# A change to a kernel

A Trainium2 kernel in raw Bass. Each change is traced through the code before it is run; then its result is given, and at the end why.

## The inputs

From the reference program:

~~~python
kernel_name = 'mk_recurrent_d1_jaxref_r4_85f685'
_drawn_inputs = setup_inputs
def setup_inputs(seed: int=0):
    np.random.seed(seed)
    _w = jnp.asarray
    def _L0_attn_setup():
        import jax, jax.numpy as jnp
        import numpy as np
        B, S, D, H = (2, 512, 512, 16)
        HD = D // H
        NEG = jnp.float32(-1000000000.0)
        key = jax.random.key(seed)
        ks = jax.random.split(key, 6)
        slopes = np.array([2 ** (-8.0 * (i + 1) / H) for i in range(H)], dtype=np.float32)
        return {'hidden_states': jax.random.normal(ks[0], (B, S, D), jnp.float32), 'qkv_w': jax.random.normal(ks[1], (3 * D, D), jnp.float32) * (1.0 / np.sqrt(D)), 'qkv_b': jax.random.normal(ks[2], (3 * D,), jnp.float32) * 0.01, 'out_w': jax.random.normal(ks[3], (D, D), jnp.float32) * (1.0 / np.sqrt(D)), 'out_b': jax.random.normal(ks[4], (D,), jnp.float32) * 0.01, 'alibi_slopes': jnp.asarray(slopes)}
    _L0_attn_in = _L0_attn_setup()
    def _L0_ffn_setup():
        import jax, jax.numpy as jnp
        import numpy as np
        B, S, H, E, K, I = (2, 256, 512, 32, 8, 192)
        key = jax.random.key(seed)
        ks = jax.random.split(key, 5)
        scaled = lambda k, shp, fan: jax.random.normal(k, shp, jnp.float32) * fan ** (-0.5)
        return {'hidden_states': jax.random.normal(ks[0], (B, S, H), jnp.float32), 'router_w': scaled(ks[1], (E, H), H), 'w_gate': scaled(ks[2], (E, H, I), H), 'w_up': scaled(ks[3], (E, H, I), H), 'w_down': scaled(ks[4], (E, I, H), I)}
    _L0_ffn_in = _L0_ffn_setup()
    _d = {'L0_attn_hidden_states': _L0_attn_in['hidden_states'], 'L0_attn_qkv_w': _L0_attn_in['qkv_w'], 'L0_attn_qkv_b': _L0_attn_in['qkv_b'], 'L0_attn_out_w': _L0_attn_in['out_w'], 'L0_attn_out_b': _L0_attn_in['out_b'], 'L0_attn_alibi_slopes': _L0_attn_in['alibi_slopes'], 'L0_ffn_router_w': _L0_ffn_in['router_w'], 'L0_ffn_w_gate': _L0_ffn_in['w_gate'], 'L0_ffn_w_up': _L0_ffn_in['w_up'], 'L0_ffn_w_down': _L0_ffn_in['w_down']}
    _x0 = _d['L0_attn_hidden_states']
    _d['L0_attn_hidden_states'] = jax.random.normal(jax.random.fold_in(jax.random.key(seed), 1), (2, 1024, 512), dtype=_x0.dtype)
    del _x0
    return _d
def setup_inputs(seed=0):
    import zlib
    import numpy as np
    out = dict(_drawn_inputs(seed))
    spreads = {}
    factors = {'L0_attn_qkv_b': 40.9, 'L0_attn_out_b': 44.5}
    for name, (base, spread) in spreads.items():
        noise = np.random.default_rng([zlib.crc32(name.encode()), seed]).standard_normal(out[name].shape)
        drawn = base * np.exp(spread * noise) if base else spread * noise
        out[name] = jnp.asarray(drawn.astype(out[name].dtype))
    for name, factor in factors.items():
        out[name] = (out[name] * factor).astype(out[name].dtype)
    return out
~~~

## The kernel

This version passes the check below. Parts that the changes do not touch are left out, as marked.

~~~python
from contextlib import ExitStack
import concourse.bass as bass
from concourse import mybir
ALU = mybir.AluOpType
ACT = mybir.ActivationFunctionType
AX_X = mybir.AxisListType.X
F32 = mybir.dt.float32
F16 = mybir.dt.float16
SX = 16.0
SW = 64.0
UNSCALE = 1.0 / (SX * SW)
SPROB = 4096.0
def attention_times_moe_kernel(nc, x, qkv_w, qkv_b, out_w, out_b, slopes, router_w, w_gate, w_up, w_down, out):
    B, S, D = x.shape
    H = slopes.shape[0]
    HD = D // H
    E, _, I = w_gate.shape
    P = 128
    T = B * S
    NT = T // P
    C = D // P
    QT = S // P
    RQ = 3 * D // P
    RO = D // P
    NTOK = 512
    TG = T // NTOK
    SUB = NTOK // P
    IA, IB = P, I - P
    EPS = 1e-5
    SS = SX * SX
    SCRATCH = 12320
# ... lines 32 to 36 left out
    qk_dram = nc.dram_tensor("qk_parts", [2, 2 * D, T], F16, kind="Internal").ap()
    o_dram = nc.dram_tensor("o_sums", [D, T], F32, kind="Internal").ap()
    den_dram = nc.dram_tensor("o_dens", [H, T], F32, kind="Internal").ap()
    rden_dram = nc.dram_tensor("o_rdens", [H, T], F32, kind="Internal").ap()
    with ExitStack() as ctx:
        def sb(name, shape, dt=F32):
            return ctx.enter_context(nc.sbuf_tensor(name, shape, dt))
        def sem(name):
            return ctx.enter_context(nc.semaphore(name))
        bank = ctx.enter_context(nc.psum_tensor("bank", [P, 8, 512], F32))
# ... lines 47 to 69 left out
        NR = H * T // P
# ... lines 71 to 79 left out
        def carve(at, shape, dt=F32):
            n = 1
            for d in shape[1:]:
                n *= d
            words = n if dt == F32 else n // 2
            v = scratch[:, at:at + words]
            if dt != F32:
                v = v.bitcast(dt)
            if len(shape) == 3:
                v = v.rearrange("p (a b) -> p a b", a=shape[1])
            return v, at + words
# ... lines 91 to 103 left out
        at = 0
        qs, ks, pr, alibi = [], [], [], []
        for i in range(2):
            v, at = carve(at, [P, S], F16); qs.append(v)
            v, at = carve(at, [P, S], F16); ks.append(v)
        tb, at = carve(at, [P, S], F16)
        for i in range(2):
            v, at = carve(at, [P, S]); pr.append(v)
        for i in range(2):
            v, at = carve(at, [P, S]); alibi.append(v)
        rel, at = carve(at, [P, S])
        o_sb, v_cur, p_hl = [], [], []
        for i in range(2):
            v, at = carve(at, [P, S]); o_sb.append(v)
        for i in range(2):
            v, at = carve(at, [P, QT, 2 * HD + 1], F16); v_cur.append(v)
            v, at = carve(at, [P, S], F16)
            w, at = carve(at, [P, S], F16); p_hl.append([v, w])
        assert at <= SCRATCH, at
        at = 0
# ... lines 124 to 173 left out
        qk_hi = sem("qk_hi")
        qk_st = [sem(f"qk_st{i}") for i in range(4)]
        logits_ok = sem("logits_ok")
        ev_act = sem("ev_act")
        rch = sem("rch")
        consts_ok = sem("consts_ok")
        kb_ok = sem("kb_ok")
        dch = sem("dch")
        pch = sem("pch")
        kch = sem("kch")
        qk_in = [sem(f"qk_in{i}") for i in range(2)]
        slope_rel = sem("slope_rel")
        alibi_ok = sem("alibi_ok")
        s_full = sem("s_full")
        scores_seen = sem("scores_seen")
        slope_seen = sem("slope_seen")
        maxima_seen = sem("maxima_seen")
        s_free = sem("s_free")
        rows_ok = sem("rows_ok")
        rows_t = sem("rows_t")
        rows_in = sem("rows_in")
        st_full = sem("st_full")
        p_ok = sem("p_ok")
        pv_done = sem("pv_done")
        o_out = sem("o_out")
        v_hi = sem("v_hi")
        v_ok = sem("v_ok")
        v_one = sem("v_one")
        ph_ok = sem("ph_ok")
        plo_ok = sem("plo_ok")
        p_seen = sem("p_seen")
        o_lo = sem("o_lo")
        o_st = [sem(f"o_st{i}") for i in range(2)]
        ot_ld = sem("ot_ld")
        den_ld = sem("den_ld")
        rden_ok = sem("rden_ok")
        rden_st = sem("rden_st")
        wraw_ld = sem("wraw_ld")
        w16_hi = sem("w16_hi")
        w16_lo = sem("w16_lo")
        gu_full = [sem(f"gu_full{i}") for i in range(3)]
        tanh_ok = sem("tanh_ok")
        aA_ok = sem("aA_ok")
        aB_ok = sem("aB_ok")
        hf_ok = sem("hf_ok")
        h_hi = sem("h_hi")
        hA_lo = sem("hA_lo")
        hB_lo = sem("hB_lo")
        y_full = sem("y_full")
        y_free = sem("y_free")
        acc_zero = sem("acc_zero")
        rb_ld = [sem(f"rb_ld{i}") for i in range(2)]
        rb_seen = sem("rb_seen")
        on_ok = sem("on_ok")
        ot_hi = sem("ot_hi")
        ot_lo = sem("ot_lo")
        s_out = sem("s_out")
        th_ok = sem("th_ok")
        fin_ok = sem("fin_ok")
        xr_ld = [sem(f"xr_ld{i}") for i in range(2)]
        out_st = [sem(f"out_st{i}") for i in range(2)]
        block = ctx.enter_context(nc.Block())
        NI_W = RQ + RO
        NI_R = NI_W + 1
        NI = NI_R + NT
        NPROJ = 8 * TG
        HEADS = B * H
        PAIR = [(hh, b) for hh in range(2) for b in range(B)]
        NL = len(PAIR)
        AUG = 3 * HD
        KR = AUG + 3 * QT
        @block.sync
        def _(sp):
            for s in range(TG):
                sp.sem_inc(qk_st[s], 16)
            for s in range(2):
                sp.sem_inc(out_st[s], 16)
                sp.sem_inc(o_st[s], 32)
            for i in range(4):
                sp.dma_start(o_all[:, 4 * i:4 * i + 4, :], x_t[:, 4 * i:4 * i + 4, :]).then_inc(x_ld[i], 16)
            sp.dma_start(qk_bias[:, :], qkv_b[0:2 * D].rearrange("(r p) -> p r", p=P),
                         allow_slow_non_contiguous=True).then_inc(const_ld[0], 16)
            sp.dma_start(v_bias[:, :], qkv_b[2 * D:3 * D].partition_broadcast(P)).then_inc(const_ld[1], 16)
            sp.dma_start(o_bias[:, :], out_b.partition_broadcast(P)).then_inc(const_ld[2], 16)
# ... lines 258 to 278 left out
            def load_head(row, b):
                tok = slice(b * S, (b + 1) * S)
                for k, j in enumerate((0, 0, 1)):
                    sp.dma_start(qs[b][HD * k:HD * (k + 1), :],
                                 qk_dram[j, bass.ds(row, HD), tok]).then_inc(qk_in[b], 16)
                for k, j in enumerate((0, 1, 0)):
                    sp.dma_start(ks[b][HD * k:HD * (k + 1), :],
                                 qk_dram[j, bass.ds(row + D, HD), tok]).then_inc(qk_in[b], 16)
            def store_head(h, b):
                tok = slice(b * S, (b + 1) * S)
                sp.wait_ge(o_out, h * 2 + (b + 2))
                sp.dma_start(o_dram[bass.ds(h * HD, HD), tok], o_sb[b][0:HD, :]).then_inc(o_st[b], 16)
                sp.dma_start(den_dram[bass.ds(h, 1), tok], o_sb[b][2 * HD:2 * HD + 1, :]).then_inc(o_st[b], 16)
# ... lines 292 to 320 left out
            def load_rden(g):
                for s in range(2):
                    sp.wait_ge(on_ok, g * 2 + (s + 1))
                    for q in range(P // HD):
                        rows = rden_dram.rearrange("(c q) t -> q c t", c=C)[q:q + 1, :, bass.ds((g * 2 + s) * P, P)]\
                            .broadcast_to([HD, C, P])
                        sp.dma_start(rb[s][q * HD:(q + 1) * HD, :, :], rows).then_inc(rb_ld[s], 16)
            load_rden(0)
            sp.wait_ge(y_free, 4 + E * NT)
            def output_dma(g, tail):
                for s in range(2):
                    sp.wait_ge(fin_ok, g * 2 + 2)
                    sp.dma_start(xr[s], x_t[:, bass.ds(g * 2 + s, 1), :].rearrange("p t d -> p (t d)")).then_inc(xr_ld[s], 16)
                if not tail:
                    load_rden(g + 1)
                for s in range(2):
                    sp.wait_ge(fin_ok, g * 2 + (s + 3))
                    sp.dma_start(out_t[:, bass.ds(g * 2 + s, 1), :].rearrange("p t d -> p (t d)"), fin[s]).then_inc(out_st[s], 16)
# ... lines 339 to 344 left out
        def _(pe):
# ... lines 346 to 350 left out
            def turn(src, rows, n_bank):
                view = bank[:, n_bank, :].rearrange("p (c q) -> p c q", c=C)
                for c in range(C):
                    last = pe.transpose(view[:, c, 0:rows], src[0:rows, c * P:(c + 1) * P], ident[0:rows, 0:rows])
                return last.then_inc(tp_full, 1)
# ... lines 356 to 372 left out
            pe.wait_ge(tp_lo, NI + 2)
            def three(o, aT, b, first=True, last=True, **kw):
                for k, (i, j) in enumerate(((0, 0), (0, 1), (1, 0))):
                    ins = pe.matmul(o, aT(i), b(j), start=first and k == 0, stop=last and k == 2, **kw)
                return ins
# ... lines 378 to 415 left out
            def shift_rows(n):
                pe.wait_ge(rows_ok, n + 1)
                t = bank[:, 0, :].bitcast(F16)
                for i in range(QT):
                    ins = pe.transpose(t[0:3 * QT, i * P:(i + 1) * P],
                                       rows16[:, i, :, :].rearrange("p j r -> p (j r)"), identh[:, :])
                ins.then_inc(rows_t, 1)
            def scores_t(n, b, j):
                if j == 0:
                    pe.wait_ge(rows_in, n + 2)
                pe.wait_ge(p_ok, n * QT + (j + 1))
                queries = S - j * P
                for a in range(0, queries, 512):
# ... lines 429 to 435 left out
            def values(n, l, j):
# ... lines 437 to 440 left out
                for part in range(2):
                    for half in range(2):
                        a, z = max(j * P, half * 512), (half + 1) * 512
                        if a < z:
                            ins = pe.matmul(bank[0:2 * HD + 1, 6 + half, a - half * 512:512], v_cur[l % 2][:, j, :],
                                            p_hl[j % 2][part][:, a - j * P:z - j * P], start=(j == 0 and part == 0),
                                            stop=(j == 4 * half + 3 and part == 1))
                ins.then_inc(pv_done, 1)
            def four_heads(g, tail):
                for l, (hh, b) in enumerate(PAIR):
                    n = g * NL + l
                    more = not (tail and l == NL - 1)
                    l1 = (l + 1) % NL
                    nb = PAIR[l1][1]
                    nh = g * 2 + (hh + b)
                    for j in range(2, QT):
                        if more and j < 2 + QT // 2:
                            for k in (2 * j - 4, 2 * j - 3):
                                scores((n + 1, nh), nb, k)
                        scores_t(n, b, j)
                        values(n, l, j - 2)
                    if more:
                        shift_rows(n + 1)
                    values(n, l, QT - 2)
                    if more:
                        scores_t(n + 1, nb, 0)
                    values(n, l, QT - 1)
                    if more:
                        scores_t(n + 1, nb, 1)
# ... lines 470 to 476 left out
            with pe.Fori(0, H // 2 - 1) as g:
                four_heads(g, False)
            four_heads(H // 2 - 1, True)
            pe.wait_ge(o_out, HEADS + 1)
            def gate_up(e, es, tg, n):
                if tg == 0:
                    pe.wait_ge(w16_lo, e + 2)
                for m in range(3):
                    if n is not FIRST:
                        pe.wait_ge(aA_ok, n) if m == 0 else pe.wait_ge(hf_ok, n * 2 + m)
                    for c in range(C):
                        ins = three(bank[:, m, :], lambda i: wgu16[es][i][:, c, m, :],
                                    lambda j: xT[j][:, c, SUB * tg:SUB * (tg + 1), :].rearrange("p t q -> p (t q)"),
                                    c == 0, c == C - 1)
                    ins.then_inc(gu_full[m], 1)
            def down(es, n, k):
                pe.wait_ge(hA_lo, n + 2)
                pe.wait_ge(hB_lo, n + 1)
                for s in range(SUB):
                    cols = slice(s * P, (s + 1) * P)
                    pe.wait_ge(y_free, n * 4 + (s + 1))
                    y = bank[:, 3 + s, :]
                    three(y, lambda i: hA[k][i][:, cols], lambda j: wda16[es][j], True, False)
                    pe.matmul(y, hB[k][:, cols], wdb16[es][0], start=False, stop=False)
                    pe.matmul(y, hB[k][0:IB, cols], wdb16[es][1][0:IB, :], start=False, stop=True)\
                        .then_inc(y_full, 1)
            def expert_pair(g, tail):
                for s in range(8):
                    if s < 7:
                        gate_up(g * 2 + (s + 1) // 4, (s + 1) // 4, (s + 1) % 4, g * 8 + (s + 1))
                    elif not tail:
                        gate_up(g * 2 + 2, 0, 0, g * 8 + 8)
                    down(s // 4, g * 8 + s, s % 2)
            FIRST = None
            gate_up(0, 0, 0, FIRST)
            with pe.Fori(0, E // 2 - 1) as g:
                expert_pair(g, False)
            expert_pair(E // 2 - 1, True)
            pe.wait_ge(y_free, 4 + E * NT)
            with pe.Fori(0, NT // 2) as g:
# ... lines 517 to 525 left out
        def _(act):
            act.sem_inc(rows_in, 1)
            act.sem_inc(p_ok, 2)
            act.wait_ge(var_ok, 1)
            act.activation(small[:, 0, :], small[:, 1, :], ACT.Sqrt).then_inc(std_ok, 1)
            def bank4(n):
                return bank[:, n, :].rearrange("p (c q) -> p c q", c=C)
            with act.Fori(0, (RQ + RO) // 4) as g:
                for s in range(4):
                    act.wait_ge(tp_full, g * 4 + (s + 1))
                    act.activation(wT[0][:, :, bass.ds(g * 4 + s, 1), :].rearrange("p c r q -> p c (r q)"),
                                   bank4(s % 2), ACT.Copy, scale=SW).then_inc(tp_hi, 1)
            act.wait_ge(tp_full, NI_R)
            act.activation(rT[0][:, :, :], bank4(0)[:, :, 0:E], ACT.Copy, scale=SW).then_inc(tp_hi, 1)
            with act.Fori(0, NT // 2) as g:
                for s in range(2):
                    act.wait_ge(tp_full, g * 2 + (NI_R + s + 1))
                    act.activation(xT[0][:, :, bass.ds(g * 2 + s, 1), :].rearrange("p c t q -> p c (t q)"),
                                   bank4((1 + s) % 2), ACT.Copy, scale=SX).then_inc(tp_hi, 1)
            with act.Fori(0, 8) as r:
                for s in range(TG):
                    act.wait_ge(proj_free, r * 4 + (s + 5))
                    act.wait_ge(qk_st[s], r * 32 + 16)
                    act.activation(qk_p[0][s], qk_f[s], ACT.Copy).then_inc(qk_hi, 1)
            act.wait_ge(rstd_ok, 2)
            act.activation(rl, rr, ACT.Exp).then_inc(ev_act, 1)
            def head_bias(h, hh):
                act.activation(alibi[hh], rel, ACT.Copy, scale=slope[:, bass.ds(h, 1)]).then_inc(slope_rel, 1)
            def rows_under_q(n, b):
                act.wait_ge(rows_t, n + 2)
                act.activation(qs[b][AUG:KR, :], bank[0:3 * QT, 0, :].bitcast(F16), ACT.Copy).then_inc(rows_in, 1)
            def lay_values(h, l):
                b = PAIR[l][1]
                act.activation(v_cur[l % 2][:, :, 0:HD], v_sb[:, b * QT:(b + 1) * QT, bass.ds(h, 1), 0:HD]
                               .rearrange("p j h d -> p j (h d)"), ACT.Copy, scale=SX).then_inc(v_hi, 1)
            def softmax(n, l, j):
                act.wait_ge(st_full, n * QT + (j + 1))
                act.wait_ge(plo_ok, n * QT + (j + 1))
                act.activation(pr[j % 2][:, 0:S - j * P],
                               bank[:, 2 + 2 * (j % 2):4 + 2 * (j % 2), :].rearrange("p a k -> p (a k)")[:, 0:S - j * P],
                               ACT.Exp, scale=1.0 / SS, bias=k_bias4[:, l:l + 1]).then_inc(p_ok, 1)
            def take_lo(n, h, b):
                act.wait_ge(pv_done, n * QT + (QT + 2))
                act.wait_ge(o_st[b], h * 32 + 32)
                act.activation(o_sb[b][0:2 * HD + 1, :],
                               bank[0:2 * HD + 1, 6:8, :].rearrange("p a k -> p (a k)"), ACT.Copy).then_inc(o_lo, 1)
            def four_heads(g, tail):
                for l, (hh, b) in enumerate(PAIR):
                    n = g * NL + l
                    more = not (tail and l == NL - 1)
                    l1 = (l + 1) % NL
                    nh = g * 2 + (hh + b)
                    for j in range(2, QT):
                        if j == 4 and more:
                            lay_values(nh, l1)
                        softmax(n, l, j)
                    if b == 0 and not tail:
                        act.wait_ge(s_free, n * QT + (2 * QT + 1))
                        act.sem_inc(maxima_seen, 1)
                        head_bias(g * 2 + (hh + 2), hh)
                    if more:
                        rows_under_q(n + 1, PAIR[l1][1])
                        softmax(n + 1, l1, 0)
                    take_lo(n, g * 2 + hh, b)
                    if more:
                        softmax(n + 1, l1, 1)
            act.wait_ge(kb_ok, 2)
            act.wait_ge(alibi_ok, 1)
            for hh in range(2):
                head_bias(hh, hh)
            act.wait_ge(proj_free, NPROJ + NT + 4)
            lay_values(0, 0)
            rows_under_q(0, 0)
            for j in range(2):
                softmax(0, 0, j)
            with act.Fori(0, H // 2 - 1) as g:
                four_heads(g, False)
            four_heads(H // 2 - 1, True)
            def split_hi(e, es, freed):
                act.wait_ge(wraw_ld, e * 80 + 80)
                if freed is not None:
                    act.wait_ge(y_full, freed)
                w = wgu16[es][0]
                act.activation(w[:, :, 0, :], wg_raw[0][:, :, 0:IA], ACT.Copy, scale=SW)
                act.activation(w[:, :, 1, :], wu_raw[0][:, :, 0:IA], ACT.Copy, scale=SW)
                act.activation(w[:, :, 2, 0:IB], wg_raw[0][:, :, IA:I], ACT.Copy, scale=SW)
                act.activation(w[:, :, 2, IB:P], wu_raw[0][:, :, IA:I], ACT.Copy, scale=SW)
                act.activation(wda16[es][0], wda_raw[0], ACT.Copy, scale=SW)
                act.activation(wdb16[es][0], wdb_raw[0], ACT.Copy, scale=SW).then_inc(w16_hi, 1)
            def hidden_act(n, k, used):
                act.wait_ge(gu_full[0], n + 1)
                act.wait_ge(hf_ok, n * 2 + 2)
                act.activation(tA, bank[:, 0, :], ACT.Tanh, scale=0.5 * UNSCALE).then_inc(tanh_ok, 1)
                act.wait_ge(gu_full[2], n + 1)
                act.activation(tB[0:IB, :], bank[0:IB, 2, :], ACT.Tanh, scale=0.5 * UNSCALE).then_inc(tanh_ok, 1)
                act.wait_ge(y_full, used)
                act.wait_ge(hf_ok, n * 2 + 3)
                act.activation(hA[k][0], h_f[:, 0, :], ACT.Copy).then_inc(h_hi, 1)
                act.wait_ge(hf_ok, n * 2 + 4)
                act.activation(hB[k][0:IB, :], h_f[0:IB, 1, :], ACT.Copy).then_inc(h_hi, 1)
            def pair_act(g, tail):
                for s in range(8):
                    hidden_act(g * 8 + s, s % 2, g * 32 + (4 * s + 4))
                    if s == 0:
                        split_hi(g * 2 + 1, 1, g * 32 + 8)
                    if s == 4 and not tail:
                        split_hi(g * 2 + 2, 0, g * 32 + 24)
            split_hi(0, 0, None)
            with act.Fori(0, E // 2 - 1) as g:
                pair_act(g, False)
            pair_act(E // 2 - 1, True)
            with act.Fori(0, NT // 2) as g:
                for s in range(2):
                    act.wait_ge(on_ok, g * 2 + (s + 3))
                    act.wait_ge(s_out, g * 2 + 2)
                    act.activation(oT[s][0], on[s], ACT.Copy, scale=SX).then_inc(ot_hi, 1)
                for s in range(2):
                    act.wait_ge(fin_ok, g * 2 + 2)
                    act.activation(th[s], acc[:, bass.ds(g * 2 + s, 1), :].rearrange("p t d -> p (t d)"),
                                   ACT.Tanh, scale=0.5).then_inc(th_ok, 1)
        @block.vector
        def _(dve):
            dve.sem_inc(tp_lo, 2)
            dve.sem_inc(plo_ok, 2)
            dve.sem_inc(proj_free, 4)
            dve.sem_inc(s_free, 1)
            dve.sem_inc(o_out, 1)
            dve.sem_inc(y_free, 4)
            dve.sem_inc(hf_ok, 2)
            dve.sem_inc(ot_lo, 2)
            dve.sem_inc(w16_lo, 1)
            dve.sem_inc(fin_ok, 2)
            def bank4(n):
                return bank[:, n, :].rearrange("p (c q) -> p c q", c=C)
# ... lines 660 to 668 left out
            dve.wait_ge(dch, 2)
            dve.tensor_scalar(small[:, 1, :], mvs[:, :, 1], EPS, None, ALU.add).then_inc(var_ok, 1)
            dve.wait_ge(std_ok, 1)
            dve.reciprocal(rstd[:, :], small[:, 0, :]).then_inc(dch, 1)
            dve.wait_ge(dch, 3)
            dve.wait_ge(const_ld[3], 16)
            dve.tensor_copy(slope1[:, :], slope[:, :])
            dve.tensor_scalar(slope[:, :], slope[:, :], SS, None, ALU.mult).then_inc(rstd_ok, 1)
            dve.wait_ge(kb_ok, 1)
            dve.wait_ge(rstd_ok, 1)
            dve.tensor_tensor(k_bias[:, :], k_bias[:, :], slope1[:, :], ALU.mult).then_inc(kb_ok, 1)
            dve.memset(qk_scale[:, 0:4], UNSCALE * SX * HD ** -0.5)
            dve.memset(qk_scale[:, 4:8], UNSCALE * SX)
            dve.wait_ge(const_ld[0], 16)
            dve.tensor_scalar(qk_bias[:, 0:4], qk_bias[:, 0:4], SX * HD ** -0.5, None, ALU.mult)
            dve.tensor_scalar(qk_bias[:, 4:8], qk_bias[:, 4:8], SX, None, ALU.mult).then_inc(dch, 1)
            dve.wait_ge(dch, 4)
            with dve.Fori(0, (RQ + RO) // 4) as g:
                for s in range(4):
                    hi, lo = (wT[i][:, :, bass.ds(g * 4 + s, 1), :].rearrange("p c r q -> p c (r q)") for i in range(2))
                    dve.wait_ge(tp_hi, g * 4 + (s + 1))
                    dve.scalar_tensor_tensor(out=lo, in0=bank4(s % 2), scalar=SW, in1=hi,
                                             op0=ALU.mult, op1=ALU.subtract).then_inc(tp_lo, 1)
            dve.wait_ge(tp_hi, NI_R)
            dve.scalar_tensor_tensor(out=rT[1][:, :, :], in0=bank4(0)[:, :, 0:E], scalar=SW, in1=rT[0][:, :, :],
                                     op0=ALU.mult, op1=ALU.subtract).then_inc(tp_lo, 1)
            def normalise(t, s):
                dve.wait_ge(tp_full, t + (NI_R - 1))
                dve.tensor_scalar(xn[s], o_all[:, bass.ds(t, 1), :].rearrange("p t d -> p (t d)"),
                                  mvs[:, bass.ds(t, 1), 0:1].rearrange("p t d -> p (t d)"), rstd[:, bass.ds(t, 1)],
                                  ALU.subtract, ALU.mult).then_inc(xn_ok, 1)
            def x_lo(t, s):
                hi, lo = (xT[i][:, :, bass.ds(t, 1), :].rearrange("p c t q -> p c (t q)") for i in range(2))
                dve.wait_ge(tp_hi, t + (NI_R + 1))
                dve.scalar_tensor_tensor(out=lo, in0=bank4((1 + s) % 2), scalar=SX, in1=hi,
                                         op0=ALU.mult, op1=ALU.subtract).then_inc(tp_lo, 1)
            normalise(0, 0)
            with dve.Fori(0, NT // 2 - 1) as g:
# ... lines 707 to 712 left out
            with dve.Fori(0, 8) as r:
                for s in range(TG):
                    dve.wait_ge(proj_full, r * 4 + (s + 1))
                    dve.wait_ge(qkf_free, r * 4 + (s + 1))
                    dve.tensor_scalar(qk_f[s], bank[:, s, :], qk_scale[:, bass.ds(r, 1)], qk_bias[:, bass.ds(r, 1)],
                                      ALU.mult, ALU.add).then_inc(proj_free, 1)
            dve.wait_ge(const_ld[1], 16)
            with dve.Fori(0, NT // 4) as g:
                for s in range(4):
                    dve.wait_ge(proj_full, g * 4 + (NPROJ + s + 1))
                    dve.scalar_tensor_tensor(
                        out=v_sb[:, bass.ds(g * 4 + s, 1), :, 0:HD].rearrange("p t h d -> p (t h) d"),
                        in0=bank[:, s, :].rearrange("p (h d) -> p h d", h=H), scalar=UNSCALE,
                        in1=v_bias[:, :].rearrange("p (h d) -> p h d", h=H),
                        op0=ALU.mult, op1=ALU.add).then_inc(proj_free, 1)
            dve.wait_ge(logits_ok, 1)
            lg = bank[:, 4, :].rearrange("p (t e) -> p t e", e=E)
            dve.tensor_scalar(rl, lg, UNSCALE, None, ALU.mult).then_inc(dch, 1)
            dve.wait_ge(dch, 5)
            dve.tensor_reduce(small[:, 2, :], rl, AX_X, ALU.max).then_inc(dch, 1)
# ... lines 733 to 743 left out
            dve.wait_ge(dch, 8)
            dve.tensor_scalar(small[:, 2, :], small[:, 3, :], 1.0 / UNSCALE, None, ALU.mult).then_inc(dch, 1)
            dve.tensor_tensor(rr, rl, rr, ALU.subtract).then_inc(dch, 1)
            dve.wait_ge(dch, 10)
            dve.reciprocal(small[:, 3, :], small[:, 2, :]).then_inc(dch, 1)
            dve.wait_ge(dch, 11)
            dve.tensor_tensor(route[:, :, :], rr, small[:, 3, :].unsqueeze(2).broadcast_to([P, NT, E]), ALU.mult)\
                .then_inc(rstd_ok, 1)
            def row_max(n, k, hh):
                i = QT - 1 - k
                keys = (i + 1) * P
                if k == 0:
                    dve.wait_ge(alibi_ok, n[1] + 2)
                dve.wait_ge(s_full, n[0] * QT + (k + 1))
                dve.sem_inc(scores_seen, 1)
                dve.tensor_tensor_reduce(tb[:, 0:keys], bank[:, 0:2, :].rearrange("p a k -> p (a k)")[:, 0:keys],
                                         alibi[hh][:, S - keys:S], -1.0 / SS, 3.0e38, ALU.add, ALU.min,
                                         mn[:, i:i + 1]).then_inc(s_free, 1)
            def make_rows(n, h, l):
                dve.wait_ge(s_free, n * QT + (QT + 1))
                dve.wait_ge(rows_t, n + 1)
                dve.tensor_scalar(k_bias4[:, l:l + 1], k_bias[:, bass.ds(h, 1)], 1.0, None, ALU.mult)
                dve.scalar_tensor_tensor(out=rows_f[:, :, :], in0=q_off[:, :, :], scalar=slope1[:, bass.ds(h, 1)],
                                         in1=mn[:, :].unsqueeze(2).broadcast_to([P, QT, QT]),
                                         op0=ALU.mult, op1=ALU.add).then_inc(rch, 1)
                dve.wait_ge(rch, n * 4 + 1)
                dve.tensor_copy(rows16[:, :, :, 0], rows_f[:, :, :]).then_inc(rch, 1)
                dve.wait_ge(rch, n * 4 + 2)
                dve.tensor_tensor(rows_f[:, :, :], rows_f[:, :, :], rows16[:, :, :, 0], ALU.subtract).then_inc(rch, 1)
                dve.wait_ge(rch, n * 4 + 3)
                dve.tensor_copy(rows16[:, :, :, 1], rows_f[:, :, :]).then_inc(rch, 1)
                dve.wait_ge(rch, n * 4 + 4)
                dve.tensor_tensor(rows16[:, :, :, 2], rows_f[:, :, :], rows16[:, :, :, 1], ALU.subtract)\
                    .then_inc(rows_ok, 1)
            def p_lo(n, j):
                dve.wait_ge(ph_ok, n * QT + (j + 1))
                dve.scalar_tensor_tensor(out=p_hl[j % 2][1][:, 0:S - j * P], in0=pr[j % 2][:, 0:S - j * P],
                                         scalar=SPROB, in1=p_hl[j % 2][0][:, 0:S - j * P],
                                         op0=ALU.mult, op1=ALU.subtract).then_inc(plo_ok, 1)
            def values_lo(n, h, l):
                b = PAIR[l][1]
                dve.wait_ge(v_hi, n + 1)
                dve.scalar_tensor_tensor(out=v_cur[l % 2][:, :, HD:2 * HD],
                                         in0=v_sb[:, b * QT:(b + 1) * QT, bass.ds(h, 1), 0:HD]
                                         .rearrange("p j h d -> p j (h d)"), scalar=SX,
                                         in1=v_cur[l % 2][:, :, 0:HD], op0=ALU.mult, op1=ALU.subtract)\
                    .then_inc(v_ok, 1)
            def take_output(n, b):
                dve.wait_ge(o_lo, n + 1)
                dve.tensor_tensor(o_sb[b][0:HD, :], bank[0:HD, 6:8, :].rearrange("p a k -> p (a k)"),
                                  o_sb[b][HD:2 * HD, :], ALU.add).then_inc(o_out, 1)
            def four_heads(g, tail):
                for l, (hh, b) in enumerate(PAIR):
                    n = g * NL + l
                    more = not (tail and l == NL - 1)
                    l1 = (l + 1) % NL
                    nh = g * 2 + (hh + b)
                    for j in range(2, QT):
                        if more and j < 2 + QT // 2:
                            for k in (2 * j - 4, 2 * j - 3):
                                row_max((n + 1, nh), k, PAIR[l1][0])
                        if more and j == 6:
                            make_rows(n + 1, nh, l1)
                            values_lo(n + 1, nh, l1)
                        p_lo(n, j)
                    if more:
                        p_lo(n + 1, 0)
                    take_output(n, b)
                    if more:
                        p_lo(n + 1, 1)
            dve.wait_ge(kb_ok, 2)
            for k in range(QT):
                row_max((0, 0), k, 0)
            make_rows(0, 0, 0)
            values_lo(0, 0, 0)
            for j in range(2):
                p_lo(0, j)
            with dve.Fori(0, H // 2 - 1) as g:
                four_heads(g, False)
            four_heads(H // 2 - 1, True)
            def split_lo(e, es):
                dve.wait_ge(w16_hi, e + 1)
                hi, lo = wgu16[es]
                for d, raw, h_ in ((lo[:, :, 0, :], wg_raw[0][:, :, 0:IA], hi[:, :, 0, :]),
                                   (lo[:, :, 1, :], wu_raw[0][:, :, 0:IA], hi[:, :, 1, :]),
                                   (lo[:, :, 2, 0:IB], wg_raw[0][:, :, IA:I], hi[:, :, 2, 0:IB]),
                                   (lo[:, :, 2, IB:P], wu_raw[0][:, :, IA:I], hi[:, :, 2, IB:P]),
                                   (wda16[es][1], wda_raw[0], wda16[es][0]),
                                   (wdb16[es][1][0:IB, :], wdb_raw[0][0:IB, :], wdb16[es][0][0:IB, :])):
                    ins = dve.scalar_tensor_tensor(out=d, in0=raw, scalar=SW, in1=h_,
                                                   op0=ALU.mult, op1=ALU.subtract)
                ins.then_inc(w16_lo, 1)
            def hidden(n):
                dve.wait_ge(tanh_ok, n * 2 + 1)
                dve.scalar_tensor_tensor(out=aA, in0=tA, scalar=1.0, in1=bank[:, 0, :],
                                         op0=ALU.add, op1=ALU.mult).then_inc(aA_ok, 1)
                dve.wait_ge(tanh_ok, n * 2 + 2)
                dve.scalar_tensor_tensor(out=aB[0:IB, :], in0=tB[0:IB, :], scalar=1.0, in1=bank[0:IB, 2, :],
                                         op0=ALU.add, op1=ALU.mult).then_inc(aB_ok, 1)
                dve.wait_ge(gu_full[1], n + 1)
                dve.wait_ge(aA_ok, n + 1)
                dve.wait_ge(hA_lo, n + 1)
                s = 0.5 * UNSCALE * UNSCALE * SX
                dve.scalar_tensor_tensor(out=h_f[:, 0, :], in0=bank[:, 1, :], scalar=s, in1=aA,
                                         op0=ALU.mult, op1=ALU.mult).then_inc(hf_ok, 1)
                dve.wait_ge(aB_ok, n + 1)
                dve.scalar_tensor_tensor(out=h_f[0:IB, 1, :], in0=bank[IB:P, 2, :], scalar=s, in1=aB[0:IB, :],
                                         op0=ALU.mult, op1=ALU.mult).then_inc(hf_ok, 1)
            def hidden_lo(n, k):
                dve.wait_ge(h_hi, n * 2 + 2)
                dve.tensor_tensor(hB[k][IB:P, :], h_f[0:IB, 1, :], hB[k][0:IB, :], ALU.subtract).then_inc(hB_lo, 1)
            def combine(e, tg, n):
                for s in range(SUB):
                    t = tg * SUB + s
                    dve.wait_ge(y_full, n * 4 + (s + 9))
                    dve.scalar_tensor_tensor(out=acc[:, t, :], in0=bank[:, 3 + s, :],
                                             scalar=route[:, t, bass.ds(e, 1)] if not isinstance(e, int)
                                             else route[:, t, e:e + 1],
                                             in1=acc[:, t, :], op0=ALU.mult, op1=ALU.add).then_inc(y_free, 1)
            def pair_dve(g, tail):
                for s in range(8):
                    if s < 7 or not tail:
                        hidden(g * 8 + (s + 1))
                    if s == 0:
                        split_lo(g * 2 + 1, 1)
                    if s == 4 and not tail:
                        split_lo(g * 2 + 2, 0)
                    combine(g * 2 + s // 4, s % 4, g * 8 + s)
                    if s < 7 or not tail:
                        hidden_lo(g * 8 + (s + 1), (s + 1) % 2)
            dve.wait_ge(den_ld, 16)
# ... lines 875 to 879 left out
            with dve.Fori(0, E // 2 - 1) as g:
                pair_dve(g, False)
            pair_dve(E // 2 - 1, True)
            dve.wait_ge(const_ld[2], 16)
            DB = 11
            with dve.Fori(0, NT // 2) as g:
                for s in range(2):
                    dve.wait_ge(ot_hi, g * 2 + (s + 1))
                    dve.scalar_tensor_tensor(out=oT[s][1], in0=on[s], scalar=SX, in1=oT[s][0],
                                             op0=ALU.mult, op1=ALU.subtract).then_inc(ot_lo, 1)
                for s in range(2):
                    a = acc[:, bass.ds(g * 2 + s, 1), :].rearrange("p t d -> p (t d)")
                    dve.wait_ge(th_ok, g * 2 + (s + 1))
                    dve.wait_ge(out_st[s], g * 16 + 16)
                    dve.scalar_tensor_tensor(out=ga[s], in0=th[s], scalar=1.0, in1=a, op0=ALU.add, op1=ALU.mult)\
                        .then_inc(dch, 1)
                    dve.wait_ge(s_out, g * 2 + (s + 3))
                    dve.scalar_tensor_tensor(out=fin[s], in0=bank[:, 2 + s, :], scalar=UNSCALE, in1=o_bias[:, :],
                                             op0=ALU.mult, op1=ALU.add).then_inc(dch, 1)
                    dve.wait_ge(dch, g * 6 + (DB + 3 * s + 2))
                    dve.scalar_tensor_tensor(out=ga[s], in0=ga[s], scalar=0.5, in1=fin[s], op0=ALU.mult,
                                             op1=ALU.mult).then_inc(dch, 1)
                    dve.wait_ge(dch, g * 6 + (DB + 3 * s + 3))
                    dve.wait_ge(xr_ld[s], g * 16 + 16)
                    dve.tensor_tensor(fin[s], ga[s], xr[s], ALU.add).then_inc(fin_ok, 1)
        @block.gpsimd
        def _(pool):
            pool.sem_inc(qkf_free, 4)
            pool.sem_inc(hA_lo, 1)
            pool.sem_inc(on_ok, 2)
            pool.memset(ident[:, :], 0.0).then_inc(pch, 1)
            pool.wait_ge(pch, 1)
# ... lines 912 to 917 left out
            pool.iota(q_off[:, :, :], pattern=[[-P, QT], [P, QT]], base=0, channel_multiplier=-1,
                      allow_small_or_imprecise_dtypes=True)
            pool.iota(k_bias[:, :], pattern=[[0, H]], base=0, channel_multiplier=1,
                      allow_small_or_imprecise_dtypes=True).then_inc(kb_ok, 1)
            pool.wait_ge(pch, 2)
            pool.affine_select(out=ident16[:, :], in_=ident16[:, :], compare_op=ALU.not_equal, fill=SS,
# ... lines 924 to 931 left out
                    pool.wait_ge(qk_hi, r * 4 + (s + 1))
                    pool.tensor_tensor(qk_p[1][s], qk_f[s], qk_p[0][s], ALU.subtract).then_inc(qkf_free, 1)
            pool.wait_ge(rstd_ok, 3)
            for s in range(TG):
                pool.wait_ge(qk_st[s], 8 * 2 * 16 + 16)
            for b in range(B):
                r = ks[b][AUG:KR, :]
                v = r.rearrange("p (j k) -> p j k", j=QT)
                pool.memset(r, SS).then_inc(kch, 1)
                pool.wait_ge(kch, 3 * b + 1)
                pool.affine_select(out=v, in_=v, compare_op=ALU.is_ge, fill=0.0, base=0,
                                   pattern=[[-3, QT], [0, P]], channel_multiplier=1).then_inc(kch, 1)
                pool.wait_ge(kch, 3 * b + 2)
                pool.affine_select(out=v, in_=v, compare_op=ALU.is_ge, fill=0.0, base=2,
                                   pattern=[[3, QT], [0, P]], channel_multiplier=-1).then_inc(kch, 1)
            pool.wait_ge(kch, 3 * B)
            pool.sem_inc(consts_ok, 1)
            pool.iota(rel, pattern=[[1, S]], base=P - S, channel_multiplier=-1,
                      allow_small_or_imprecise_dtypes=True).then_inc(alibi_ok, 1)
            pool.wait_ge(alibi_ok, 1)
            pool.wait_ge(const_ld[3], 16)
            no_key = pool.to_reg(-1.0e9 * SS)
            for b in range(2):
                ins = pool.memset(v_cur[b][:, :, 2 * HD:2 * HD + 1], SX)
            ins.then_inc(v_one, 1)
            def late_keys(h, hh):
                pool.wait_ge(slope_rel, h + 1)
                pool.sem_inc(slope_seen, 1)
                pool.affine_select(out=alibi[hh], in_=alibi[hh], compare_op=ALU.is_ge, fill=no_key,
                                   base=S - P, pattern=[[-1, S]], channel_multiplier=1).then_inc(alibi_ok, 1)
            def p_hi(n, j):
                pool.wait_ge(p_ok, n * QT + (j + 3))
                pool.wait_ge(pv_done, n * QT + (j + 1))
                pool.sem_inc(p_seen, 1)
                pool.tensor_scalar(p_hl[j % 2][0][:, 0:S - j * P], pr[j % 2][:, 0:S - j * P], SPROB, None, ALU.mult)\
                    .then_inc(ph_ok, 1)
            def four_heads(g, tail):
                for l, (hh, b) in enumerate(PAIR):
                    n = g * NL + l
                    for j in range(2, QT):
                        p_hi(n, j)
                    if b == 0 and not tail:
                        late_keys(g * 2 + (hh + 2), hh)
                    if not (tail and l == NL - 1):
                        for j in range(2):
                            p_hi(n + 1, j)
            for hh in range(2):
                late_keys(hh, hh)
            for j in range(2):
                p_hi(0, j)
            with pool.Fori(0, H // 2 - 1) as g:
                four_heads(g, False)
            four_heads(H // 2 - 1, True)
            def hidden_lo(n, k):
                pool.wait_ge(h_hi, n * 2 + 1)
                pool.tensor_tensor(hA[k][1], h_f[:, 0, :], hA[k][0], ALU.subtract).then_inc(hA_lo, 1)
            pool.wait_ge(o_out, HEADS + 1)
            pool.memset(acc, 0.0).then_inc(acc_zero, 1)
            with pool.Fori(0, E * TG // 2) as g:
                for k in range(2):
                    hidden_lo(g * 2 + k, k)
            pool.wait_ge(ot_ld, 16)
            pool.wait_ge(y_free, 4 + E * NT)
            with pool.Fori(0, NT // 2) as g:
                for s in range(2):
                    pool.wait_ge(rb_ld[s], g * 64 + 64)
                    pool.sem_inc(rb_seen, 1)
                    pool.wait_ge(ot_lo, g * 2 + 2)
                    pool.tensor_tensor(on[s], o_T[:, :, bass.ds((g * 2 + s) * P, P)], rb[s], ALU.mult)\
                        .then_inc(on_ok, 1)
_INS = ['L0_attn_hidden_states', 'L0_attn_qkv_w', 'L0_attn_qkv_b', 'L0_attn_out_w', 'L0_attn_out_b',
        'L0_attn_alibi_slopes', 'L0_ffn_router_w', 'L0_ffn_w_gate', 'L0_ffn_w_up', 'L0_ffn_w_down']
_OUTS = [((2, 1024, 512), 'float32')]
def kernel(**inputs):
    import numpy as _np
    import concourse.bacc as _bacc
    from concourse import mybir as _mybir
    from concourse.bass_utils import run_bass_kernel_spmd as _run
    nc = _bacc.Bacc("TRN2", target_bir_lowering=False, num_devices=1)
    arrays, args = {}, []
    for name in _INS:
        a = _np.ascontiguousarray(inputs[name])
        arrays[f"in_{name}_dram"] = a
        args.append(nc.dram_tensor(f"in_{name}_dram", a.shape, _mybir.dt.from_np(a.dtype), kind="ExternalInput").ap())
    for i, (shape, dtype) in enumerate(_OUTS):
        dt = _mybir.dt.from_np(_np.dtype(dtype))
        args.append(nc.dram_tensor(f"out_{i}_dram", shape, dt, kind="ExternalOutput").ap())
# ... lines 1019 to 1023 left out
~~~

## The check

Each version is built for the chip and then run in the instruction-level simulator with its race detector on. The run must end, and the outputs must be finite and agree with the reference within bounds. A version can fail by a data race, a semaphore race, a deadlock, NaN or inf, wrong values, a read of memory that it has not written, or a refusal by the build. The simulator fills memory that was never written with NaN and refuses most reads of bytes that still belong to an earlier tile.

## Change 1, to the kernel above

~~~diff
--- before.py
+++ after.py
@@ -201,7 +201,6 @@
         v_one = sem("v_one")
         ph_ok = sem("ph_ok")
         plo_ok = sem("plo_ok")
-        p_seen = sem("p_seen")
         o_lo = sem("o_lo")
         o_st = [sem(f"o_st{i}") for i in range(2)]
         ot_ld = sem("ot_ld")
@@ -564,6 +563,11 @@
                 act.activation(pr[j % 2][:, 0:S - j * P],
                                bank[:, 2 + 2 * (j % 2):4 + 2 * (j % 2), :].rearrange("p a k -> p (a k)")[:, 0:S - j * P],
                                ACT.Exp, scale=1.0 / SS, bias=k_bias4[:, l:l + 1]).then_inc(p_ok, 1)
+            def p_hi(n, j):
+                act.wait_ge(p_ok, n * QT + (j + 3))
+                act.wait_ge(pv_done, n * QT + (j + 1))
+                act.activation(p_hl[j % 2][0][:, 0:S - j * P], pr[j % 2][:, 0:S - j * P], ACT.Copy, scale=SPROB)\
+                    .then_inc(ph_ok, 1)
             def take_lo(n, h, b):
                 act.wait_ge(pv_done, n * QT + (QT + 2))
                 act.wait_ge(o_st[b], h * 32 + 32)
@@ -579,6 +583,8 @@
                         if j == 4 and more:
                             lay_values(nh, l1)
                         softmax(n, l, j)
+                        p_hi(n, j - 1)
+                    p_hi(n, QT - 1)
                     if b == 0 and not tail:
                         act.wait_ge(s_free, n * QT + (2 * QT + 1))
                         act.sem_inc(maxima_seen, 1)
@@ -589,6 +595,7 @@
                     take_lo(n, g * 2 + hh, b)
                     if more:
                         softmax(n + 1, l1, 1)
+                        p_hi(n + 1, 0)
             act.wait_ge(kb_ok, 2)
             act.wait_ge(alibi_ok, 1)
             for hh in range(2):
@@ -598,6 +605,7 @@
             rows_under_q(0, 0)
             for j in range(2):
                 softmax(0, 0, j)
+            p_hi(0, 0)
             with act.Fori(0, H // 2 - 1) as g:
                 four_heads(g, False)
             four_heads(H // 2 - 1, True)
@@ -959,29 +967,11 @@
                 pool.sem_inc(slope_seen, 1)
                 pool.affine_select(out=alibi[hh], in_=alibi[hh], compare_op=ALU.is_ge, fill=no_key,
                                    base=S - P, pattern=[[-1, S]], channel_multiplier=1).then_inc(alibi_ok, 1)
-            def p_hi(n, j):
-                pool.wait_ge(p_ok, n * QT + (j + 3))
-                pool.wait_ge(pv_done, n * QT + (j + 1))
-                pool.sem_inc(p_seen, 1)
-                pool.tensor_scalar(p_hl[j % 2][0][:, 0:S - j * P], pr[j % 2][:, 0:S - j * P], SPROB, None, ALU.mult)\
-                    .then_inc(ph_ok, 1)
-            def four_heads(g, tail):
-                for l, (hh, b) in enumerate(PAIR):
-                    n = g * NL + l
-                    for j in range(2, QT):
-                        p_hi(n, j)
-                    if b == 0 and not tail:
-                        late_keys(g * 2 + (hh + 2), hh)
-                    if not (tail and l == NL - 1):
-                        for j in range(2):
-                            p_hi(n + 1, j)
             for hh in range(2):
                 late_keys(hh, hh)
-            for j in range(2):
-                p_hi(0, j)
             with pool.Fori(0, H // 2 - 1) as g:
-                four_heads(g, False)
-            four_heads(H // 2 - 1, True)
+                for hh in range(2):
+                    late_keys(g * 2 + (hh + 2), hh)
             def hidden_lo(n, k):
                 pool.wait_ge(h_hi, n * 2 + 1)
                 pool.tensor_tensor(hA[k][1], h_f[:, 0, :], hA[k][0], ALU.subtract).then_inc(hA_lo, 1)
~~~

### Trace

1. Hunks in order.
 - The declaration `p_seen = sem("p_seen")` is dropped.
 - ACT gains `p_hi(n, j)`: waits on `p_ok` and `pv_done`, reads `pr[j % 2]`, writes `p_hl[j % 2][0]`, increments `ph_ok`.
 - In ACT `four_heads`, `p_hi(n, j - 1)` follows each `softmax(n, l, j)`, and `p_hi(n, QT - 1)` follows the loop.
 - `p_hi(n + 1, 0)` follows `softmax(n + 1, l1, 1)`.
 - The ACT prologue gains only `p_hi(0, 0)`.
 - Pool loses `p_hi`, its `four_heads` and the prologue's two `p_hi` calls. It keeps `late_keys`, now two per trip of `Fori(0, H // 2 - 1)`.

2. `p_seen`. The only printed use was `pool.sem_inc(p_seen, 1)`, which is removed, and no printed line waits on it. An unprinted use cannot be excluded, but none is shown.

3. Operand legality. `act.activation(p_hl[j % 2][0][...], pr[j % 2][...], ACT.Copy, scale=SPROB)` reads F32 SBUF and writes F16 SBUF. The Trainium skill's ScalarE page gives `func(scale * in + bias)` with a plain copy available. The shapes `[P, S - j*P]` agree. Exponentials up to about 1 times 4096 fit F16. It closes.

4. Is the read of `pr` after `softmax` on the same engine ordered? `act.wait_ge(p_ok, n * QT + (j + 3))` with the initial 2 requires softmax tile n*8+j to be complete. For n=0, j=0 it needs 3, which is the first softmax. Increments come from ACT alone. Ordered.

5. Is `pr[j % 2]` overwritten while `p_hi` reads it? `softmax(n, l, j+2)` waits `plo_ok >= n*8+j+3`, and with the initial 2 that is `p_lo(n, j)`. That instruction waited `ph_ok >= n*8+j+1`, the completion of `p_hi(n, j)`. Closed by the `plo_ok` line.

6. Is `p_hl[j % 2][0]` free? `act.wait_ge(pv_done, n * QT + (j + 1))`. `take_lo` asks `n*QT + QT + 2` for all eight values of head n, so the count starts two ahead, and j+1 stands for `values(n, j-2)`, the previous user of that slot. Ordered.

7. `late_keys` without the surrounding `p_hi`. It waits `slope_rel >= h + 1`. ACT's `head_bias` for head 2 comes after `s_free >= n*QT + 2*QT + 1`, with n=0 giving 17, so both batches' row maxima have finished with `alibi[0]`. The loop issues heads 2, 3, 4, ..., H-1 in the same order as ACT, and the tail has none on either side. Closed by `slope_rel`.

8. Now the order of queues, since `p_hi` has moved behind `softmax` on one in-order engine. The DVE prologue is:
 `for j in range(2): p_lo(0, j)`, before its `Fori`.
 `p_lo(0, 1)` waits `ph_ok >= 2`, meaning two `p_hi` completions. The old Pool prologue gave both before its loop. The new ACT prologue gives one, `p_hi(0, 0)`. The second, `p_hi(0, 1)`, is the line after `softmax(0, 0, 2)` in the first trip of `four_heads`.

9. What does `softmax(0, 0, 2)` need? `plo_ok >= 3`: initial 2 plus `p_lo(0, 0)`, which `p_hi(0, 0)` enables. Met. Also `st_full >= 3`, the third transposed score tile, which belongs to `scores_t(0, 0, 2)` on PE.

10. Where is `scores_t(0, 0, 2)` on PE? In `four_heads`, j=2:
 `for k in (2 * j - 4, 2 * j - 3): scores((n + 1, nh), nb, k)` and then `scores_t(n, b, j)`.
 So PE issues `scores((1, 0), 1, 0)`, `scores((1, 0), 1, 1)`, then the tile that ACT wants. The Trainium skill states that matmuls start and complete in program order, so a wait in either call holds the later tile.

11. Can the second of these calls go before DVE has consumed the first? The consumer is `row_max((1, 0), 0, ...)`. It reads `bank[:, 0:2, :]` with `keys = (i + 1) * P`: for k=0, i=7, keys=1024, both banks whole. For k=1, keys=896, again banks 0 and 1. There is a single score buffer. Writing k=1 before the k=0 read has ended would destroy it and collide in PSUM, so the score producer must be gated by `s_free`, incremented by each `row_max` and started at 1. The body of `scores` is left out. That gate is inferred from the single buffer and from `s_free` being one ahead; without it the passing version would race on the same banks.

12. Where is `row_max((1, 0), 0, ...)` on DVE? In `four_heads`, j=2, after the whole prologue and hence after `p_lo(0, 1)`. A `wait_ge` blocks everything later on that engine.

13. Following the cycle at n=0:
 - DVE stands at `p_lo(0, 1)`, `ph_ok` = 1, wanting 2.
 - ACT stands at `softmax(0, 0, 2)`, `st_full` = 2, wanting 3; `p_hi(0, 1)` is behind it.
 - PE has issued `scores((1, 0), 1, 0)`, whose `s_free` is 9 after head 0's eight maxima plus 1. It stands at the k=1 call, which needs one further `s_free`, i.e. 10; `scores_t(0, 0, 2)` is behind it.
 - `s_free` = 10 comes from `row_max` k=0 of head 1, behind `p_lo(0, 1)` on DVE.
 No member can move, and Pool has no part left that could supply `ph_ok`.

14. Did the earlier version have this cycle? There, Pool's `p_hi(0, 1)` needed only `p_ok >= 4` and `pv_done >= 2`, both met after `softmax(0, 0, 1)`, with no need of tile 2. DVE passed `p_lo(0, 1)` and reached `row_max`. The dependence on `softmax(0, 0, 2)` is new, so the passing behaviour is consistent with the gate in step 11.

15. Other places. At a head's end, ACT issues `softmax(n+1, l1, 1)`, then `p_hi(n+1, 0)`, while DVE has `p_lo(n+1, 0)`, `take_output`, `p_lo(n+1, 1)`. The first two are served. The third again waits for `p_hi(n+1, 1)` behind `softmax(n+1, 2)`, with the same PE order, so the same cycle would recur at each such boundary. Inside a head, for j=2, 3 and 4, DVE's `p_lo(n, j)` comes after the row maxima of its trip, and `p_hi(n, j)` waits behind `softmax(n, j+1)`, whose tile lies behind the next trip's two `scores` calls on PE. These need row maxima behind `p_lo(n, j)`, so that order also closes a cycle for early j.

16. Weighing. Memory ordering around `pr`, `p_hl` and `alibi` holds. The queue order does not: the first trip locks PE, ACT and DVE on every schedule, given a gate on the single score buffer. The unprinted body of `scores` is the only reservation; an ungated body would be a PSUM race already in the passing code. The forecast is a deadlock at the first head.

Verdict before the run: it deadlocks (chance of passing: 4 in 100).

### Result

The version deadlocked.

~~~text
DeadlockException: Deadlock detected!
simulate(): machine quiescent with 10 timeline(s) still parked — deadlock:
  Core 0: PE waits for DVE, DVE waits for ACT, ACT waits for PE.
  The program has branches, so an instruction said to be still to come may never run.
  Core 0: PE is stuck at I-1123 (Matmult, kernel.py:412): s_free (Sem147) is 9 and must be >= 10. DVE I-6482 (ISA, kernel.py:767) would add 1, but comes 7 instructions after I-4668, where DVE is stuck; 55 more instructions would add to it.
  Core 0: DVE is stuck at I-4668 (TensorScalarPtr, kernel.py:788): ph_ok (Sem158) is 1 and must be >= 2. ACT I-3354 (Activation, kernel.py:569) would add 1, but comes 4 instructions after I-3346, where ACT is stuck; 62 more instructions would add to it.
  Core 0: ACT is stuck at I-3346 (EventSemaphore, just before kernel.py:563): st_full (Sem151) is 2 and must be >= 3. PE I-1132 (Matmult, kernel.py:429) would add 1, but comes 5 instructions after I-1123, where PE is stuck; 61 more instructions would add to it.
  Core 0: PL is stuck at I-6151 (EventSemaphore, just before kernel.py:968): slope_rel (Sem141) is 2 and must be >= 3. ACT I-3421 (Activation, kernel.py:552) would add 1, but comes 38 instructions after I-3346, where ACT is stuck; 1 more instruction would add to it.
  Core 0: SP is stuck at I-6255 (Fus
~~~

## Trying a fix

Steps 8 to 13 found it: `p_lo(0, 1)` wants `ph_ok` 2, but `p_hi(0, 1)` follows `softmax(0, 0, 2)`, which holds at `st_full` 2 of 3, while PE needs `s_free` 10. Each `p_hi` must precede the next `softmax`, also at the head boundaries and later tiles of step 15.

~~~diff
--- before.py
+++ after.py
@@ -584,6 +584,5 @@
                             lay_values(nh, l1)
                         softmax(n, l, j)
-                        p_hi(n, j - 1)
-                    p_hi(n, QT - 1)
+                        p_hi(n, j)
                     if b == 0 and not tail:
                         act.wait_ge(s_free, n * QT + (2 * QT + 1))
@@ -593,8 +592,9 @@
                         rows_under_q(n + 1, PAIR[l1][1])
                         softmax(n + 1, l1, 0)
+                        p_hi(n + 1, 0)
                     take_lo(n, g * 2 + hh, b)
                     if more:
                         softmax(n + 1, l1, 1)
-                        p_hi(n + 1, 0)
+                        p_hi(n + 1, 1)
             act.wait_ge(kb_ok, 2)
             act.wait_ge(alibi_ok, 1)
@@ -606,5 +606,5 @@
             for j in range(2):
                 softmax(0, 0, j)
-            p_hi(0, 0)
+                p_hi(0, j)
             with act.Fori(0, H // 2 - 1) as g:
                 four_heads(g, False)
~~~

Each `p_hi(n, j)` now needs only its own `softmax` and `values(n, j - 2)`, which PE issues before the next trip's `scores`; so `p_lo` and the row maxima can advance. At a boundary the needed values precede `take_lo`. Counts stay the same: eight `ph_ok` per head. The remaining risk is a left-out wait in `values`, or a race that the deadlock hid, but the printed `p_ok`, `pv_done` and `plo_ok` waits order the buffers. Chance of passing: 91 in 100.

The patched version passed the check.

The run confirms the cure on the simulator; a chip run was not made. `p_hi` stays on ACT, and Pool gets none of its lines back. The order given up is `softmax(n, l, j + 1)` ahead of `p_hi(n, j)`. "Each `p_hi` must precede the next `softmax`" is too strong: in trips from j=6, and in the last head, PE issues no `scores` ahead of the tile. Nor did `p_hi(0, 0)` have to precede `softmax(0, 0, 1)`: the failing run reached `ph_ok` 1 with the two in the other order. No hunk ran alone.

## Why change 1 failed

Each engine works through its own stream in order, so moving a stage makes it wait for everything placed in front of it. The Trainium skill's page "Trainium Architecture — The Big Picture" says that the engines have their own streams and synchronise only by semaphores, so a chip would hang too. Before the change, Pool's own stream protected these lines: its prologue issued both `p_hi` calls without waiting for tile 2.

The trace in hindsight. Steps 8 to 13 decided it, and the recounted values agree with the message.

Step 15 overreaches for the last head: `more` is false in its trips, so PE issues no `scores` ahead of their `scores_t` calls, and no cycle closes at the boundary into that head or inside it. The other recurrences in step 15 were not run apart from the first, but the printed order supports them, and the patched version reorders those places as well.

Step 11 inferred the gate inside `scores` from left-out lines; the message settles it, since PE is stuck on `s_free` at a Matmult. Step 6 took the head start of `pv_done` from `take_lo`, its first increments being unprinted. Step 2 could not exclude an unprinted use of `p_seen`; the patched version passes without the declaration.

To carry over. When a stage moves from its own engine into another engine's in-order stream, compare, in the prologue and at each point of the loop, how many of its results each consumer demands with how many the new stream has issued by then. Where one is missing, follow the waits of whatever now stands in front of it: if they lead back to that consumer, the order deadlocks.
